# A change to a kernel

A Trainium2 kernel in Tile for eight cores. Each change is traced through the code before it is run; then its result is given, and at the end why.

## The inputs

From the reference program:

~~~python
kernel_name = 'mk_seq_preln_d1_jaxref_r8_7d34bc'
_drawn_inputs = setup_float32
def setup_float32(seed: int=0):
    np.random.seed(seed)
    _w = jnp.asarray
    def _L0_attn_setup():
        import jax, jax.numpy as jnp
        import numpy as np
        key = jax.random.key(0)
        k1, k2, k3 = jax.random.split(key, 3)
        N, S, D = (8, 256, 128)
        x = jax.random.normal(k1, (N, S, D), dtype=jnp.float32)
        std = np.sqrt(2.0 / D).astype(np.float32)
        w_lhs = jax.random.normal(k2, (1, 1, D), dtype=jnp.float32) * std
        w_rhs = jax.random.normal(k3, (1, 1, D), dtype=jnp.float32) * std
        return {'x': x, 'w_lhs': w_lhs, 'w_rhs': w_rhs}
    _L0_attn_in = _L0_attn_setup()
    def _L0_ffn_setup():
        import math
        import jax, jax.numpy as jnp
        import numpy as np
        TOP_K = 2
        _GELU_C = math.sqrt(2.0 / math.pi)
        def gelu_new(x):
            return 0.5 * x * (1.0 + jnp.tanh(_GELU_C * (x + 0.044715 * x * x * x)))
        key = jax.random.key(0)
        ks = jax.random.split(key, 6)
        B, T, C, E, H = (2, 256, 128, 8, 512)
        s_in = 1.0 / math.sqrt(C)
        s_hid = 1.0 / math.sqrt(H)
        return {'x': jax.random.normal(ks[0], (B, T, C), dtype=jnp.float32), 'router_w': jax.random.normal(ks[1], (E, C), dtype=jnp.float32) * s_in, 'w_fc': jax.random.normal(ks[2], (E, C, H), dtype=jnp.float32) * s_in, 'b_fc': jax.random.normal(ks[3], (E, H), dtype=jnp.float32) * 0.02, 'w_proj': jax.random.normal(ks[4], (E, H, C), dtype=jnp.float32) * s_hid, 'b_proj': jax.random.normal(ks[5], (E, C), dtype=jnp.float32) * 0.02}
    _L0_ffn_in = _L0_ffn_setup()
    _d = {'L0_attn_x': _L0_attn_in['x'], 'L0_attn_w_lhs': _L0_attn_in['w_lhs'], 'L0_attn_w_rhs': _L0_attn_in['w_rhs'], 'L0_ffn_router_w': _L0_ffn_in['router_w'], 'L0_ffn_w_fc': _L0_ffn_in['w_fc'], 'L0_ffn_b_fc': _L0_ffn_in['b_fc'], 'L0_ffn_w_proj': _L0_ffn_in['w_proj'], 'L0_ffn_b_proj': _L0_ffn_in['b_proj']}
    _x0 = _d['L0_attn_x']
    _d['L0_attn_x'] = jax.random.normal(jax.random.fold_in(jax.random.key(0), 1), (4, 1024, 128), dtype=_x0.dtype)
    del _x0
    return _d
def setup_float32(seed=0):
    import zlib
    import numpy as np
    out = dict(_drawn_inputs(seed))
    spreads = {}
    factors = {'L0_ffn_b_fc': 6.116, 'L0_ffn_b_proj': 4.093}
    for name, (base, spread) in spreads.items():
        noise = np.random.default_rng([zlib.crc32(name.encode()), seed]).standard_normal(out[name].shape)
        drawn = base * np.exp(spread * noise) if base else spread * noise
        out[name] = jnp.asarray(drawn.astype(out[name].dtype))
    for name, factor in factors.items():
        out[name] = (out[name] * factor).astype(out[name].dtype)
    return out
def setup_inputs():
    return {k: jnp.asarray(v).astype(jnp.bfloat16) for k, v in setup_float32(0).items()}
~~~

## The kernel

This version passes the check below.

~~~python
import concourse.bass as bass
from concourse import mybir
from concourse.masks import make_identity
F32 = mybir.dt.float32
BF = mybir.dt.bfloat16
ACT = mybir.ActivationFunctionType
ALU = mybir.AluOpType
ET = mybir.EngineType
PSUM = bass.MemoryType.PSUM
def input_shard_spec():
    return {"L0_attn_x": (("core_a", "core_b"), None, None)}
def kernel(tc, ins, outs):
    nc = tc.nc
    x = ins["L0_attn_x"]
    wl, wr = ins["L0_attn_w_lhs"], ins["L0_attn_w_rhs"]
    rw = ins["L0_ffn_router_w"]
    wfc, bfc = ins["L0_ffn_w_fc"], ins["L0_ffn_b_fc"]
    wpj, bpj = ins["L0_ffn_w_proj"], ins["L0_ffn_b_proj"]
    out = outs[0]
    with tc.tile_pool(name="sb", bufs=1) as sb, tc.tile_pool(name="wk", bufs=3) as wk, \
         tc.tile_pool(name="psA", bufs=2, space=PSUM) as psA, \
         tc.tile_pool(name="psB", bufs=2, space=PSUM) as psB, \
         tc.tile_pool(name="psC", bufs=2, space=PSUM) as psC, \
         tc.manual_schedule(engines={ET.PE, ET.Activation, ET.DVE, ET.SP, ET.Pool}):
        S = lambda shape, dt, name: sb.tile(shape, dt, name=name)
        warm = S([128, 512], BF, "warm")
        nc.vector.memset(warm[:], 0.0)
        pw0 = psA.tile([128, 512], F32, name="pw0", tag="a")
        def warmup(n, w=512):
            for _ in range(n):
                nc.tensor.matmul(pw0[:, 0:w], lhsT=warm[:, 0:128], rhs=warm[:, 0:w], start=True, stop=True)
        warmup(9)
        warmup(2, 256)
        xs = S([128, 8, 128], BF, "xs")
        nc.sync.dma_start(out=xs.rearrange("p (h j) d -> p h (j d)", h=2),
                          in_=x.rearrange("n (h p j) d -> p (n h) (j d)", h=2, p=128))
        wlr = S([128, 2], BF, "wlr")
        nc.scalar.dma_start(out=wlr[:, 0:1], in_=wl.rearrange("a b d -> d (a b)"))
        nc.scalar.dma_start(out=wlr[:, 1:2], in_=wr.rearrange("a b d -> d (a b)"))
        w1r = S([128, 8, 512], BF, "w1r")
        w1b = S([128, 8, 512], BF, "w1b")
        w1 = S([128, 8, 512], BF, "w1")
        w2 = S([128, 8, 4, 128], BF, "w2")
        wfcv = wfc.rearrange("e c h -> c e h")
        for q in range(2):
            es = slice(4 * q, 4 * q + 4)
            nc.sync.dma_start(out=w1r[:, es, :], in_=wfcv[:, es, :])
            nc.sync.dma_start(out=w1b[:, es, :], in_=wfcv[0:1, es, :].broadcast_to([128, 4, 512]))
        nc.sync.dma_start(out=w2[:], in_=wpj.rearrange("e (p j) c -> p e j c", j=4))
        rws = S([8, 128], BF, "rws")
        nc.gpsimd.dma_start(out=rws[:], in_=rw[:, :])
        bps = S([8, 128], BF, "bps")
        nc.gpsimd.dma_start(out=bps[:], in_=bpj[:, :])
        nc.scalar.preload_act_table_set("natural_log_exp_and_others")
        own = nc.vector.snap((nc.vector.partition_id() % 2) * 4)
        wrow = S([1, 2, 128], BF, "wrow")
        nc.scalar.dma_start(out=wrow[:, 0, :], in_=wl.rearrange("a b d -> a (b d)"))
        nc.scalar.dma_start(out=wrow[:, 1, :], in_=wr.rearrange("a b d -> a (b d)"))
        wprod = S([1, 128], F32, "wprod")
        wmax = S([1, 1], F32, "wmax")
        flag = S([1, 1], mybir.dt.int32, "flag")
        guard_engines = [ET.PE, ET.Activation, ET.DVE, ET.Pool, ET.SP]
        guard_regs = nc.alloc_registers("guard", engines=guard_engines)
        def guard_flag():
            nc.vector.tensor_tensor(wprod[:], wrow[:, 0, :], wrow[:, 1, :], op=ALU.mult)
            nc.vector.tensor_reduce(wmax[:], wprod[:], axis=mybir.AxisListType.X, op=ALU.max,
                                    apply_absolute_value=True)
            nc.vector.tensor_scalar(flag[:], wmax[:], 128.0, 60.0, op0=ALU.mult, op1=ALU.is_gt)
        def guard_load(*engines):
            for e in engines:
                nc.engines[e].reg_load(guard_regs[e], flag[0:1, 0:1])
        ident = S([128, 128], BF, "ident")
        make_identity(nc, ident[:])
        identf = S([128, 128], F32, "identf")
        make_identity(nc, identf[:])
        mhalf = S([128, 8], F32, "mhalf")
        nc.gpsimd.memset(mhalf[:], -0.5)
        iot = S([128, 8], F32, "iot")
        nc.gpsimd.iota(iot[:], pattern=[[1, 8]], base=0, channel_multiplier=0, allow_small_or_imprecise_dtypes=True)
        xn = S([128, 8, 130], BF, "xn")
        nc.gpsimd.memset(xn[:, :, 128:130], 1.0)
        eps = S([128, 1], F32, "eps")
        nc.gpsimd.memset(eps[:], 1e-5)
        wcol = S([128, 1], F32, "wcol")
        st = S([128, 8, 6], F32, "st")
        mv = S([128, 8, 2], F32, "mv")
        rstd = S([128, 8], F32, "rstd")
        xo = S([128, 4, 128], BF, "xo")
        kT = S([128, 8, 128], BF, "kT")
        qT = S([128, 512], BF, "qT")
        def src(k):
            off = own + k if k < 4 else (4 - own) + (k - 4)
            return xs[:, bass.ds(off, 1), :].rearrange("p a d -> p (a d)")
        def rstd_act(r, v):
            nc.scalar.activation(r, v, ACT.Ln, bias=eps[:, 0:1])
            nc.scalar.activation(r, r, ACT.Exp, scale=-0.5)
        def bn(lo, hi):
            for k in range(lo, hi):
                nc.vector.bn_stats(st[:, k, :], src(k))
        def aggr(lo, hi):
            for k in range(lo, hi):
                nc.vector.bn_aggr(mv[:, k, :], st[:, k, :])
        def norm(k):
            nc.vector.tensor_scalar(xn[:, k, 0:128], src(k), mv[:, k, 0:1], rstd[:, k:k + 1],
                                    op0=ALU.subtract, op1=ALU.mult)
        nc.gpsimd.tensor_tensor(wcol[:], wlr[:, 0:1], wlr[:, 1:2], op=ALU.mult)
        bn(0, 4)
        aggr(0, 4)
        rstd_act(rstd[:, 0:4], mv[:, 0:4, 1])
        bn(4, 7)
        pt0 = [psC.tile([128, 2, 128], BF, name=f"pt0{i}", tag="c") for i in range(2)]
        for k in range(4):
            norm(k)
            nc.tensor.transpose(pt0[k // 2][:, k % 2, :], xn[:, k, 0:128], ident[:])
            if k < 3:
                warmup(1, 128)
        warmup(2, 256)
        nc.vector.tensor_copy(kT[:, 0:2, :], pt0[0][:])
        bn(7, 8)
        nc.vector.tensor_copy(kT[:, 2:4, :], pt0[1][:])
        aggr(4, 8)
        rstd_act(rstd[:, 4:8], mv[:, 4:8, 1])
        nc.vector.tensor_scalar(qT[:], kT[:, 0:4, :].rearrange("p a b -> p (a b)"), wcol[:, 0:1], None, op0=ALU.mult)
        def other_T():
            for k in range(4, 8):
                norm(k)
            pt1 = psC.tile([128, 4, 128], BF, name="pt1", tag="c")
            for k in range(4, 8):
                nc.tensor.transpose(pt1[:, k - 4, :], xn[:, k, 0:128], ident[:])
            nc.vector.tensor_copy(kT[:, 4:8, :], pt1[:])
        ex = [S([128, 8, 256], BF, f"ex{h}") for h in range(2)]
        av01 = [psB.tile([128, 129], F32, name=f"av{h}", tag="b") for h in range(2)]
        av = {0: av01[0][:], 1: av01[1][:]}
        def scores(h, g):
            sc = psA.tile([128, 4, 256], F32, name="sc", tag="a")
            for i in range(4):
                nc.tensor.matmul(sc[:, i, :], lhsT=kT[:, 4 * g + i, :], rhs=qT[:, h * 256:(h + 1) * 256],
                                 start=True, stop=True)
            return sc
        def exps(h, g, sc, lo=0, hi=256):
            nc.scalar.activation(ex[h][:, 4 * g:4 * g + 4, lo:hi], sc[:, :, lo:hi], ACT.Exp)
        def avmm(s, g):
            for t in range(4 * g, 4 * g + 4):
                nc.tensor.matmul(av[s], lhsT=ex[s // 2][:, t, (s % 2) * 128:(s % 2) * 128 + 128],
                                 rhs=xn[:, t, 0:129], start=(t == 0), stop=(t == 7))
        x1 = S([128, 4, 128], F32, "x1")
        rl = S([128, 4], F32, "rl")
        st2 = S([128, 4, 6], F32, "st2")
        mv2 = S([128, 4, 2], F32, "mv2")
        rs2 = S([128, 4], F32, "rs2")
        xn2 = S([128, 4, 128], BF, "xn2")
        nc.gpsimd.memset(xn2[:, :, 0:1], 1.0)
        hT = S([128, 4, 128], BF, "hT")
        x1T = S([128, 4, 128], F32, "x1T")
        def recip(s):
            nc.vector.reciprocal(rl[:, s:s + 1], av[s][:, 128:129])
        def add1(s):
            nc.vector.scalar_tensor_tensor(x1[:, s, :], in0=av[s][:, 0:128], scalar=rl[:, s:s + 1],
                                           in1=src(s), op0=ALU.mult, op1=ALU.add)
        def bn2(s):
            nc.vector.bn_stats(st2[:, s, :], x1[:, s, :])
        def ag2(s):
            nc.vector.bn_aggr(mv2[:, s, :], st2[:, s, :])
        def rstd2(lo, hi):
            hs = slice(lo, hi)
            nc.gpsimd.tensor_scalar(rs2[:, hs], mv2[:, hs, 1], 1e-5, None, op0=ALU.add)
            nc.gpsimd.tensor_tensor(rs2[:, hs], rs2[:, hs], mhalf[:, hs], op=ALU.pow)
        def ln2(lo, hi):
            for s in range(lo, hi):
                nc.vector.tensor_scalar(xn2[:, s, 1:128], x1[:, s, 1:128], mv2[:, s, 0:1], rs2[:, s:s + 1],
                                        op0=ALU.subtract, op1=ALU.mult)
        def ln2T(lo, hi):
            pt = psC.tile([128, hi - lo, 128], BF, name="pt2", tag="c")
            for s in range(lo, hi):
                nc.tensor.transpose(pt[:, s - lo, :], xn2[:, s, :], ident[:])
            return pt
        def ln2Tc(lo, hi, pt):
            nc.vector.tensor_copy(hT[:, lo:hi, :], pt[:])
        rwT = S([128, 8], F32, "rwT")
        rwc = S([8, 128], F32, "rwc")
        rwm = S([8, 1], F32, "rwm")
        def router_prep():
            nc.vector.tensor_reduce(rwm[:], rws[:], axis=mybir.AxisListType.X, op=ALU.add)
            nc.vector.tensor_scalar(rwm[:], rwm[:], 1.0 / 128, None, op0=ALU.mult)
            nc.vector.tensor_scalar(rwc[:], rws[:], rwm[:, 0:1], None, op0=ALU.subtract)
        def router_prep_T():
            prw = psC.tile([128, 8], F32, name="prw", tag="c")
            nc.tensor.transpose(prw[:], rwc[:], identf[0:8, 0:8])
            nc.vector.tensor_copy(rwT[:], prw[:])
        top = S([128, 4, 8], F32, "top")
        tix = S([128, 4, 8], mybir.dt.uint32, "tix")
        tif = S([128, 4, 2], F32, "tif")
        dl = S([128, 4, 1], F32, "dl")
        th = S([128, 4, 1], F32, "th")
        hsum = S([128, 4, 8], F32, "hsum")
        hdif = S([128, 4, 8], F32, "hdif")
        r1 = S([128, 4, 8], F32, "r1")
        r2 = S([128, 4, 8], F32, "r2")
        cmb = S([128, 4, 8], F32, "cmb")
        cmbb = S([128, 4, 8], BF, "cmbb")
        acc = S([128, 4, 128], F32, "acc")
        cT = S([8, 4, 128], BF, "cT")
        lg = S([128, 4, 8], F32, "lg")
        def x1_T(lo, hi):
            pf = psC.tile([128, hi - lo, 128], F32, name="pf", tag="c")
            for s in range(lo, hi):
                nc.tensor.transpose(pf[:, s - lo, :], x1[:, s, :], identf[:])
            return pf
        def x1_Tc(lo, hi, pf):
            nc.vector.tensor_copy(x1T[:, lo:hi, :], pf[:])
        def logits(lo, hi):
            plg = psC.tile([128, hi - lo, 8], F32, name="plg", tag="c")
            for s in range(lo, hi):
                nc.tensor.matmul(plg[:, s - lo, :], lhsT=x1T[:, s, :], rhs=rwT[:], start=True, stop=True)
            return plg
        def logits_c(lo, hi, plg):
            nc.vector.tensor_copy(lg[:, lo:hi, :], plg[:])
        def router_max(lo, hi):
            hs = slice(lo, hi)
            for s in range(lo, hi):
                nc.vector.max(top[:, s, :], lg[:, s, :])
        def router_idx(lo, hi):
            hs = slice(lo, hi)
            for s in range(lo, hi):
                nc.vector.max_index(tix[:, s, :], top[:, s, :], lg[:, s, :])
            nc.vector.tensor_tensor(dl[:, hs, 0], top[:, hs, 0], top[:, hs, 1], op=ALU.subtract)
        def router_if(lo, hi):
            nc.vector.tensor_copy(tif[:, lo:hi, :], tix[:, lo:hi, 0:2])
        def router_m(lo, hi):
            hs = slice(lo, hi)
            for s in range(lo, hi):
                for q, r in ((0, r1), (1, r2)):
                    nc.vector.tensor_scalar(r[:, s, :], iot[:], tif[:, s, q:q + 1], 0.5, op0=ALU.is_equal, op1=ALU.mult)
            nc.gpsimd.tensor_tensor(hsum[:, hs, :], r1[:, hs, :], r2[:, hs, :], op=ALU.add)
            nc.gpsimd.tensor_tensor(hdif[:, hs, :], r1[:, hs, :], r2[:, hs, :], op=ALU.subtract)
        def router_dl(lo, hi):
            nc.vector.tensor_tensor(dl[:, lo:hi, 0], dl[:, lo:hi, 0], rs2[:, lo:hi], op=ALU.mult)
        def router_th(lo, hi):
            nc.scalar.activation(th[:, lo:hi, :], dl[:, lo:hi, :], ACT.Tanh, scale=0.5)
        def router_c(lo, hi):
            for s in range(lo, hi):
                nc.vector.scalar_tensor_tensor(cmb[:, s, :], in0=hdif[:, s, :], scalar=th[:, s, :], in1=hsum[:, s, :],
                                               op0=ALU.mult, op1=ALU.add)
            nc.gpsimd.tensor_copy(cmbb[:, lo:hi, :], cmb[:, lo:hi, :])
        def comb_T(lo, hi):
            pct = psC.tile([8, hi - lo, 128], BF, name="pct", tag="c")
            for s in range(lo, hi):
                nc.tensor.transpose(pct[:, s - lo, :], cmbb[:, s, :], ident[:])
            nc.vector.tensor_copy(cT[:, lo:hi, :], pct[:])
        def bias2(lo, hi, dst):
            pbp = psC.tile([128, hi - lo, 128], F32, name="pbp", tag="c")
            for s in range(lo, hi):
                nc.tensor.matmul(pbp[:, s - lo, :], lhsT=cT[:, s, :], rhs=bps[:], start=True, stop=True)
            nc.vector.tensor_tensor(dst[:, lo:hi, :], pbp[:], dst[:, lo:hi, :], op=ALU.add)
        def fold(eng, lo, hi):
            for e in range(lo, hi):
                eng.tensor_tensor(w1[:, e, :], w1r[:, e, :], w1b[:, e, :], op=ALU.subtract)
            nc.sync.dma_start(out=w1[0:1, lo:hi, :], in_=bfc[lo:hi, :].rearrange("(a e) h -> a e h", a=1))
        fold(nc.gpsimd, 2, 4)
        sc00 = scores(0, 0)
        sc10 = scores(1, 0)
        exps(0, 0, sc00)
        other_T()
        router_prep()
        fold(nc.vector, 0, 2)
        exps(1, 0, sc10)
        sc01 = scores(0, 1)
        avmm(0, 0)
        exps(0, 1, sc01, 0, 128)
        exps(0, 1, sc01, 128, 256)
        sc11 = scores(1, 1)
        exps(1, 1, sc11)
        fold(nc.gpsimd, 4, 8)
        avmm(1, 0)
        avmm(0, 1)
        recip(0)
        add1(0)
        avmm(1, 1)
        recip(1)
        bn2(0)
        add1(1)
        ag2(0)
        av23 = psA.tile([128, 2, 512], F32, name="av23", tag="a")
        av[2], av[3] = av23[:, 0, 0:129], av23[:, 1, 0:129]
        avmm(2, 0)
        pf0 = x1_T(0, 1)
        avmm(3, 0)
        router_prep_T()
        avmm(2, 1)
        avmm(3, 1)
        rstd_act(rs2[:, 0:1], mv2[:, 0:1, 1])
        nc.scalar.preload_act_table(ACT.Gelu_apprx_tanh)
        x1_Tc(0, 1, pf0)
        pl0 = logits(0, 1)
        bn2(1)
        recip(2)
        recip(3)
        ag2(1)
        logits_c(0, 1, pl0)
        ln2(0, 1)
        pt0_ = ln2T(0, 1)
        add1(2)
        router_max(0, 1)
        ln2Tc(0, 1, pt0_)
        pf1 = x1_T(1, 3)
        bn2(2)
        router_idx(0, 1)
        add1(3)
        ag2(2)
        router_if(0, 1)
        router_dl(0, 1)
        rstd2(1, 3)
        x1_Tc(1, 3, pf1)
        router_m(0, 1)
        bn2(3)
        hb = {}
        chunks = [(0, 1), (1, 2), (3, 1), (0, 2), (2, 2)]
        def ffn1(c, e):
            s0, n = chunks[c]
            p1 = psA.tile([128, 4, n * 128], F32, name="p1", tag="a")
            for j in range(4):
                nc.tensor.matmul(p1[:, j, :], lhsT=w1[:, e, j:512:4],
                                 rhs=hT[:, s0:s0 + n, :].rearrange("p a b -> p (a b)"),
                                 start=True, stop=True)
            hh = wk.tile([128, 4, n * 128], BF, name="hh")
            hb[c, e] = hh
            nc.scalar.activation(hh[:], p1[:], ACT.Gelu_apprx_tanh)
        def ffn2(c, e, out_tile):
            s0, n = chunks[c]
            hh = hb.pop((c, e))
            p2 = psB.tile([128, n, 128], F32, name="p2", tag="b")
            for i in range(n):
                for j in range(4):
                    nc.tensor.matmul(p2[:, i, :], lhsT=hh[:, j, i * 128:(i + 1) * 128], rhs=w2[:, e, j, :],
                                     start=(j == 0), stop=(j == 3))
            for i in range(n):
                s = s0 + i
                dst = out_tile[:, i, :] if e == 7 else acc[:, s, :]
                prev = x1 if e == 0 else acc
                nc.vector.scalar_tensor_tensor(dst, in0=p2[:, i, :], scalar=cmb[:, s, e:e + 1],
                                               in1=prev[:, s, :], op0=ALU.mult, op1=ALU.add)
        mine = [S([128, n, 128], BF, f"mine{c}") for c, (s0, n) in enumerate(chunks[:3])]
        every = [S([128, 8, n * 128], BF, f"every{c}") for c, (s0, n) in enumerate(chunks[:3])]
        outv = out.rearrange("n (h p j) d -> p (n h) (j d)", h=2, p=128)
        with tc.collective(replica_groups=[list(range(8))], shared_outs=[e[:] for e in every], sems=3) as cc:
            def send(c):
                cc.remote_dma_broadcast_einops(every[c][:], mine[c].rearrange("p a b -> p (a b)"),
                                               remote_sem=cc.sems[c], repeat="R p f -> S p R f")
            def recv(c):
                s0, n = chunks[c]
                cc.wait_inc(cc.sems[c], 16, acquire=[every[c][:]])
                nc.sync.dma_start(out=outv[:, :, 128 * s0:128 * (s0 + n)], in_=every[c][:])
            steps = [(c, e) for c in range(3) for e in range(8)]
            ffn1(*steps[0])
            router_th(0, 1)
            ffn1(*steps[1])
            router_c(0, 1)
            ag2(3)
            ln2(1, 2)
            for i, (c, e) in enumerate(steps):
                if i + 2 < len(steps):
                    ffn1(*steps[i + 2])
                ffn2(c, e, mine[c])
                if i == 0:
                    pl1 = logits(1, 3)
                    logits_c(1, 3, pl1)
                    ln2(2, 3)
                if i == 1:
                    router_max(1, 3)
                    rstd2(3, 4)
                if i == 2:
                    pt1_ = ln2T(1, 3)
                    ln2Tc(1, 3, pt1_)
                    router_idx(1, 3)
                if i == 3:
                    router_if(1, 3)
                    comb_T(0, 1)
                    router_dl(1, 3)
                if i == 4:
                    router_m(1, 3)
                    router_th(1, 3)
                if i == 5:
                    bias2(0, 1, acc)
                    router_c(1, 3)
                if i == 6:
                    pf3 = x1_T(3, 4)
                    x1_Tc(3, 4, pf3)
                    ln2(3, 4)
                if i == 8:
                    pl3 = logits(3, 4)
                    logits_c(3, 4, pl3)
                    comb_T(1, 3)
                if i == 9:
                    pt3_ = ln2T(3, 4)
                    ln2Tc(3, 4, pt3_)
                    router_max(3, 4)
                    bias2(1, 3, acc)
                if i == 10:
                    router_idx(3, 4)
                    router_if(3, 4)
                    router_dl(3, 4)
                    router_m(3, 4)
                if i == 11:
                    router_th(3, 4)
                if i == 12:
                    router_c(3, 4)
                if i == 13:
                    comb_T(3, 4)
                if i == 14:
                    bias2(3, 4, x1)
                    guard_flag()
                if i == 15:
                    guard_load(ET.Pool, ET.SP)
                if e == 7:
                    send(c)
                    recv(c)
        guard_load(ET.PE, ET.Activation, ET.DVE)
        def stable():
            nc.scalar.preload_act_table_set("natural_log_exp_and_others")
            mx = S([128, 4], F32, "mx")
            er = S([128, 1024], BF, "er")
            for s in range(4):
                row = psA.tile([128, 1024], F32, name="row", tag="a")
                for g in range(2):
                    nc.tensor.matmul(row[:, 512 * g:512 * g + 512], lhsT=qT[:, s * 128:(s + 1) * 128],
                                     rhs=kT[:, 4 * g:4 * g + 4, :].rearrange("p a b -> p (a b)"), start=True, stop=True)
                nc.vector.tensor_reduce(mx[:, s:s + 1], row[:], axis=mybir.AxisListType.X, op=ALU.max)
                nc.vector.tensor_scalar(mx[:, s:s + 1], mx[:, s:s + 1], -1.0, None, op0=ALU.mult)
                nc.scalar.activation(er[:], row[:], ACT.Exp, bias=mx[:, s:s + 1])
                for g in range(2):
                    pe_ = psC.tile([128, 4, 128], BF, name="pe_", tag="c")
                    for i in range(4):
                        t = 4 * g + i
                        nc.tensor.transpose(pe_[:, i, :], er[:, t * 128:(t + 1) * 128], ident[:])
                    nc.vector.tensor_copy(ex[s // 2][:, 4 * g:4 * g + 4, (s % 2) * 128:(s % 2) * 128 + 128], pe_[:])
                avs = psB.tile([128, 129], F32, name="avs", tag="b")
                av[s] = avs[:]
                avmm(s, 0)
                avmm(s, 1)
                recip(s)
                add1(s)
                bn2(s)
                ag2(s)
            rstd_act(rs2[:], mv2[:, :, 1])
            nc.scalar.preload_act_table(ACT.Gelu_apprx_tanh)
            x1_Tc(0, 4, x1_T(0, 4))
            logits_c(0, 4, logits(0, 4))
            ln2(0, 4)
            ln2Tc(0, 4, ln2T(0, 4))
            router_max(0, 4)
            router_idx(0, 4)
            router_if(0, 4)
            router_dl(0, 4)
            router_m(0, 4)
            router_th(0, 4)
            router_c(0, 4)
            comb_T(0, 4)
            bias2(0, 4, x1)
            mine_s = S([128, 4, 128], BF, "mine_s")
            every_s = S([128, 8, 512], BF, "every_s")
            with tc.collective(replica_groups=[list(range(8))], shared_outs=[every_s[:]], sems=1) as cs:
                for c in (3, 4):
                    for e in range(8):
                        ffn1(c, e)
                        ffn2(c, e, mine_s[:, chunks[c][0]:chunks[c][0] + 2, :])
                cs.remote_dma_broadcast_einops(every_s[:], mine_s.rearrange("p a b -> p (a b)"),
                                               remote_sem=cs.sems[0], repeat="R p f -> S p R f")
                cs.wait_inc(cs.sems[0], 16, acquire=[every_s[:]])
                nc.sync.dma_start(out=outv, in_=every_s[:])
        unsafe = bass.RuntimeValue.of_register_unchecked(guard_regs, min_val=0, max_val=1)
        with tc.If(unsafe != 0, preferred_fallthrough_block=False):
            stable()
~~~

## The check

Each version is built for the chip and then run in the instruction-level simulator with its race detector on. The run must end, and the outputs must be finite and agree with the reference within bounds. A version can fail by a data race, a semaphore race, a deadlock, NaN or inf, wrong values, a read of memory that it has not written, or a refusal by the build. The simulator fills memory that was never written with NaN and refuses most reads of bytes that still belong to an earlier tile. Tile gives a tile its slot at its first write; tiles of one tag take their slots in the order in which the code first writes them, while other ready work may be reordered; a deadlock over slots is found when the kernel is built.

## Change 1, to the kernel above

~~~diff
--- before.py
+++ after.py
@@ -7,6 +7,7 @@
 ALU = mybir.AluOpType
 ET = mybir.EngineType
 PSUM = bass.MemoryType.PSUM
+AXX = mybir.AxisListType.X
 def input_shard_spec():
     return {"L0_attn_x": (("core_a", "core_b"), None, None)}
 def kernel(tc, ins, outs):
@@ -31,31 +32,34 @@
                 nc.tensor.matmul(pw0[:, 0:w], lhsT=warm[:, 0:128], rhs=warm[:, 0:w], start=True, stop=True)
         warmup(9)
         warmup(2, 256)
-        xs = S([128, 8, 128], BF, "xs")
-        nc.sync.dma_start(out=xs.rearrange("p (h j) d -> p h (j d)", h=2),
-                          in_=x.rearrange("n (h p j) d -> p (n h) (j d)", h=2, p=128))
+        xs = S([128, 2, 384], BF, "xs")
+        xs3 = S([128, 2, 128], BF, "xs3")
+        xv = x.rearrange("n (h t) d -> (n h) t d", h=2)
+        nc.sync.dma_start(out=xs[:], in_=xv[:, 0:384, :].rearrange("h (p j) d -> p h (j d)", j=3))
+        for t in range(2):
+            nc.scalar.dma_start(out=xs3[64 * t:64 * t + 64], in_=xv[:, 384 + t:512:2, :].rearrange("h q d -> q h d"))
         wlr = S([128, 2], BF, "wlr")
         nc.scalar.dma_start(out=wlr[:, 0:1], in_=wl.rearrange("a b d -> d (a b)"))
         nc.scalar.dma_start(out=wlr[:, 1:2], in_=wr.rearrange("a b d -> d (a b)"))
+        nc.scalar.preload_act_table_set("natural_log_exp_and_others")
         w1r = S([128, 8, 512], BF, "w1r")
         w1b = S([128, 8, 512], BF, "w1b")
         w1 = S([128, 8, 512], BF, "w1")
         w2 = S([128, 8, 4, 128], BF, "w2")
+        bpb = S([128, 8, 128], BF, "bpb")
         wfcv = wfc.rearrange("e c h -> c e h")
         for q in range(2):
             es = slice(4 * q, 4 * q + 4)
             nc.sync.dma_start(out=w1r[:, es, :], in_=wfcv[:, es, :])
             nc.sync.dma_start(out=w1b[:, es, :], in_=wfcv[0:1, es, :].broadcast_to([128, 4, 512]))
         nc.sync.dma_start(out=w2[:], in_=wpj.rearrange("e (p j) c -> p e j c", j=4))
+        nc.sync.dma_start(out=bpb[:], in_=bpj.rearrange("(a e) c -> a e c", a=1).broadcast_to([128, 8, 128]))
         rws = S([8, 128], BF, "rws")
         nc.gpsimd.dma_start(out=rws[:], in_=rw[:, :])
-        bps = S([8, 128], BF, "bps")
-        nc.gpsimd.dma_start(out=bps[:], in_=bpj[:, :])
-        nc.scalar.preload_act_table_set("natural_log_exp_and_others")
-        own = nc.vector.snap((nc.vector.partition_id() % 2) * 4)
         wrow = S([1, 2, 128], BF, "wrow")
-        nc.scalar.dma_start(out=wrow[:, 0, :], in_=wl.rearrange("a b d -> a (b d)"))
-        nc.scalar.dma_start(out=wrow[:, 1, :], in_=wr.rearrange("a b d -> a (b d)"))
+        nc.gpsimd.dma_start(out=wrow[:, 0, :], in_=wl.rearrange("a b d -> a (b d)"))
+        nc.gpsimd.dma_start(out=wrow[:, 1, :], in_=wr.rearrange("a b d -> a (b d)"))
+        own = nc.vector.snap(nc.vector.partition_id() % 2)
         wprod = S([1, 128], F32, "wprod")
         wmax = S([1, 1], F32, "wmax")
         flag = S([1, 1], mybir.dt.int32, "flag")
@@ -63,8 +67,7 @@
         guard_regs = nc.alloc_registers("guard", engines=guard_engines)
         def guard_flag():
             nc.vector.tensor_tensor(wprod[:], wrow[:, 0, :], wrow[:, 1, :], op=ALU.mult)
-            nc.vector.tensor_reduce(wmax[:], wprod[:], axis=mybir.AxisListType.X, op=ALU.max,
-                                    apply_absolute_value=True)
+            nc.vector.tensor_reduce(wmax[:], wprod[:], axis=AXX, op=ALU.max, apply_absolute_value=True)
             nc.vector.tensor_scalar(flag[:], wmax[:], 128.0, 60.0, op0=ALU.mult, op1=ALU.is_gt)
         def guard_load(*engines):
             for e in engines:
@@ -81,16 +84,21 @@
         nc.gpsimd.memset(xn[:, :, 128:130], 1.0)
         eps = S([128, 1], F32, "eps")
         nc.gpsimd.memset(eps[:], 1e-5)
+        xn2 = S([128, 4, 128], BF, "xn2")
+        nc.gpsimd.memset(xn2[:, :, 0:1], 1.0)
         wcol = S([128, 1], F32, "wcol")
+        nc.gpsimd.tensor_tensor(wcol[:], wlr[:, 0:1], wlr[:, 1:2], op=ALU.mult)
         st = S([128, 8, 6], F32, "st")
         mv = S([128, 8, 2], F32, "mv")
         rstd = S([128, 8], F32, "rstd")
-        xo = S([128, 4, 128], BF, "xo")
         kT = S([128, 8, 128], BF, "kT")
         qT = S([128, 512], BF, "qT")
         def src(k):
-            off = own + k if k < 4 else (4 - own) + (k - 4)
-            return xs[:, bass.ds(off, 1), :].rearrange("p a d -> p (a d)")
+            half = own if k < 4 else 1 - own
+            j = k % 4
+            if j == 3:
+                return xs3[:, bass.ds(half, 1), :].rearrange("p a d -> p (a d)")
+            return xs[:, bass.ds(half, 1), 128 * j:128 * j + 128].rearrange("p a d -> p (a d)")
         def rstd_act(r, v):
             nc.scalar.activation(r, v, ACT.Ln, bias=eps[:, 0:1])
             nc.scalar.activation(r, r, ACT.Exp, scale=-0.5)
@@ -103,7 +111,6 @@
         def norm(k):
             nc.vector.tensor_scalar(xn[:, k, 0:128], src(k), mv[:, k, 0:1], rstd[:, k:k + 1],
                                     op0=ALU.subtract, op1=ALU.mult)
-        nc.gpsimd.tensor_tensor(wcol[:], wlr[:, 0:1], wlr[:, 1:2], op=ALU.mult)
         bn(0, 4)
         aggr(0, 4)
         rstd_act(rstd[:, 0:4], mv[:, 0:4, 1])
@@ -116,11 +123,13 @@
                 warmup(1, 128)
         warmup(2, 256)
         nc.vector.tensor_copy(kT[:, 0:2, :], pt0[0][:])
+        aggr(4, 7)
+        rstd_act(rstd[:, 4:7], mv[:, 4:7, 1])
+        nc.vector.tensor_copy(kT[:, 2:4, :], pt0[1][:])
         bn(7, 8)
-        nc.vector.tensor_copy(kT[:, 2:4, :], pt0[1][:])
-        aggr(4, 8)
-        rstd_act(rstd[:, 4:8], mv[:, 4:8, 1])
         nc.vector.tensor_scalar(qT[:], kT[:, 0:4, :].rearrange("p a b -> p (a b)"), wcol[:, 0:1], None, op0=ALU.mult)
+        aggr(7, 8)
+        rstd_act(rstd[:, 7:8], mv[:, 7:8, 1])
         def other_T():
             for k in range(4, 8):
                 norm(k)
@@ -148,8 +157,6 @@
         st2 = S([128, 4, 6], F32, "st2")
         mv2 = S([128, 4, 2], F32, "mv2")
         rs2 = S([128, 4], F32, "rs2")
-        xn2 = S([128, 4, 128], BF, "xn2")
-        nc.gpsimd.memset(xn2[:, :, 0:1], 1.0)
         hT = S([128, 4, 128], BF, "hT")
         x1T = S([128, 4, 128], F32, "x1T")
         def recip(s):
@@ -180,7 +187,7 @@
         rwc = S([8, 128], F32, "rwc")
         rwm = S([8, 1], F32, "rwm")
         def router_prep():
-            nc.vector.tensor_reduce(rwm[:], rws[:], axis=mybir.AxisListType.X, op=ALU.add)
+            nc.vector.tensor_reduce(rwm[:], rws[:], axis=AXX, op=ALU.add)
             nc.vector.tensor_scalar(rwm[:], rwm[:], 1.0 / 128, None, op0=ALU.mult)
             nc.vector.tensor_scalar(rwc[:], rws[:], rwm[:, 0:1], None, op0=ALU.subtract)
         def router_prep_T():
@@ -192,14 +199,14 @@
         tif = S([128, 4, 2], F32, "tif")
         dl = S([128, 4, 1], F32, "dl")
         th = S([128, 4, 1], F32, "th")
+        w12 = S([128, 4, 2], F32, "w12")
+        r1 = S([128, 4, 8], F32, "r1")
+        r2 = S([128, 4, 8], F32, "r2")
         hsum = S([128, 4, 8], F32, "hsum")
         hdif = S([128, 4, 8], F32, "hdif")
-        r1 = S([128, 4, 8], F32, "r1")
-        r2 = S([128, 4, 8], F32, "r2")
         cmb = S([128, 4, 8], F32, "cmb")
-        cmbb = S([128, 4, 8], BF, "cmbb")
         acc = S([128, 4, 128], F32, "acc")
-        cT = S([8, 4, 128], BF, "cT")
+        xb = S([128, 4, 128], F32, "xb")
         lg = S([128, 4, 8], F32, "lg")
         def x1_T(lo, hi):
             pf = psC.tile([128, hi - lo, 128], F32, name="pf", tag="c")
@@ -216,7 +223,6 @@
         def logits_c(lo, hi, plg):
             nc.vector.tensor_copy(lg[:, lo:hi, :], plg[:])
         def router_max(lo, hi):
-            hs = slice(lo, hi)
             for s in range(lo, hi):
                 nc.vector.max(top[:, s, :], lg[:, s, :])
         def router_idx(lo, hi):
@@ -226,32 +232,36 @@
             nc.vector.tensor_tensor(dl[:, hs, 0], top[:, hs, 0], top[:, hs, 1], op=ALU.subtract)
         def router_if(lo, hi):
             nc.vector.tensor_copy(tif[:, lo:hi, :], tix[:, lo:hi, 0:2])
-        def router_m(lo, hi):
-            hs = slice(lo, hi)
-            for s in range(lo, hi):
-                for q, r in ((0, r1), (1, r2)):
-                    nc.vector.tensor_scalar(r[:, s, :], iot[:], tif[:, s, q:q + 1], 0.5, op0=ALU.is_equal, op1=ALU.mult)
-            nc.gpsimd.tensor_tensor(hsum[:, hs, :], r1[:, hs, :], r2[:, hs, :], op=ALU.add)
-            nc.gpsimd.tensor_tensor(hdif[:, hs, :], r1[:, hs, :], r2[:, hs, :], op=ALU.subtract)
         def router_dl(lo, hi):
             nc.vector.tensor_tensor(dl[:, lo:hi, 0], dl[:, lo:hi, 0], rs2[:, lo:hi], op=ALU.mult)
         def router_th(lo, hi):
             nc.scalar.activation(th[:, lo:hi, :], dl[:, lo:hi, :], ACT.Tanh, scale=0.5)
+        def router_m1(s):
+            for q, r in ((0, r1), (1, r2)):
+                nc.vector.tensor_scalar(r[:, s, :], iot[:], tif[:, s, q:q + 1], 0.5, op0=ALU.is_equal, op1=ALU.mult)
+            nc.vector.tensor_tensor(hsum[:, s, :], r1[:, s, :], r2[:, s, :], op=ALU.add)
+            nc.vector.tensor_tensor(hdif[:, s, :], r1[:, s, :], r2[:, s, :], op=ALU.subtract)
+        def router_c1(s):
+            nc.vector.scalar_tensor_tensor(cmb[:, s, :], in0=hdif[:, s, :], scalar=th[:, s, :], in1=hsum[:, s, :],
+                                           op0=ALU.mult, op1=ALU.add)
+        def router_m(lo, hi):
+            hs = slice(lo, hi)
+            n = hi - lo
+            for q, r in ((0, r1), (1, r2)):
+                nc.vector.tensor_tensor(r[:, hs, :], iot[:].rearrange("p (a e) -> p a e", a=1).broadcast_to([128, n, 8]),
+                                        tif[:, hs, q:q + 1].broadcast_to([128, n, 8]), op=ALU.is_equal)
         def router_c(lo, hi):
-            for s in range(lo, hi):
-                nc.vector.scalar_tensor_tensor(cmb[:, s, :], in0=hdif[:, s, :], scalar=th[:, s, :], in1=hsum[:, s, :],
-                                               op0=ALU.mult, op1=ALU.add)
-            nc.gpsimd.tensor_copy(cmbb[:, lo:hi, :], cmb[:, lo:hi, :])
-        def comb_T(lo, hi):
-            pct = psC.tile([8, hi - lo, 128], BF, name="pct", tag="c")
-            for s in range(lo, hi):
-                nc.tensor.transpose(pct[:, s - lo, :], cmbb[:, s, :], ident[:])
-            nc.vector.tensor_copy(cT[:, lo:hi, :], pct[:])
-        def bias2(lo, hi, dst):
-            pbp = psC.tile([128, hi - lo, 128], F32, name="pbp", tag="c")
-            for s in range(lo, hi):
-                nc.tensor.matmul(pbp[:, s - lo, :], lhsT=cT[:, s, :], rhs=bps[:], start=True, stop=True)
-            nc.vector.tensor_tensor(dst[:, lo:hi, :], pbp[:], dst[:, lo:hi, :], op=ALU.add)
+            hs = slice(lo, hi)
+            n = hi - lo
+            for q, sg in ((0, 0.5), (1, -0.5)):
+                nc.vector.tensor_scalar(w12[:, hs, q:q + 1], th[:, hs, :], sg, 0.5, op0=ALU.mult, op1=ALU.add)
+            for q, r in ((0, r1), (1, r2)):
+                nc.vector.tensor_tensor(r[:, hs, :], r[:, hs, :], w12[:, hs, q:q + 1].broadcast_to([128, n, 8]), op=ALU.mult)
+            nc.vector.tensor_tensor(cmb[:, hs, :], r1[:, hs, :], r2[:, hs, :], op=ALU.add)
+        def bias2(s):
+            for e in range(8):
+                nc.gpsimd.scalar_tensor_tensor(xb[:, s, :], in0=bpb[:, e, :], scalar=cmb[:, s, e:e + 1],
+                                               in1=(x1 if e == 0 else xb)[:, s, :], op0=ALU.mult, op1=ALU.add)
         def fold(eng, lo, hi):
             for e in range(lo, hi):
                 eng.tensor_tensor(w1[:, e, :], w1r[:, e, :], w1b[:, e, :], op=ALU.subtract)
@@ -272,6 +282,7 @@
         exps(1, 1, sc11)
         fold(nc.gpsimd, 4, 8)
         avmm(1, 0)
+        router_prep_T()
         avmm(0, 1)
         recip(0)
         add1(0)
@@ -285,7 +296,6 @@
         avmm(2, 0)
         pf0 = x1_T(0, 1)
         avmm(3, 0)
-        router_prep_T()
         avmm(2, 1)
         avmm(3, 1)
         rstd_act(rs2[:, 0:1], mv2[:, 0:1, 1])
@@ -293,41 +303,38 @@
         x1_Tc(0, 1, pf0)
         pl0 = logits(0, 1)
         bn2(1)
+        ln2(0, 1)
+        pt0_ = ln2T(0, 1)
         recip(2)
         recip(3)
+        logits_c(0, 1, pl0)
+        add1(2)
+        ln2Tc(0, 1, pt0_)
+        router_max(0, 1)
+        add1(3)
+        router_idx(0, 1)
         ag2(1)
-        logits_c(0, 1, pl0)
-        ln2(0, 1)
-        pt0_ = ln2T(0, 1)
-        add1(2)
-        router_max(0, 1)
-        ln2Tc(0, 1, pt0_)
-        pf1 = x1_T(1, 3)
+        router_dl(0, 1)
+        router_if(0, 1)
+        pf1 = x1_T(1, 4)
         bn2(2)
-        router_idx(0, 1)
-        add1(3)
+        router_m1(0)
+        bn2(3)
+        x1_Tc(1, 4, pf1)
         ag2(2)
-        router_if(0, 1)
-        router_dl(0, 1)
-        rstd2(1, 3)
-        x1_Tc(1, 3, pf1)
-        router_m(0, 1)
-        bn2(3)
+        ag2(3)
+        rstd2(1, 4)
         hb = {}
-        chunks = [(0, 1), (1, 2), (3, 1), (0, 2), (2, 2)]
-        def ffn1(c, e):
-            s0, n = chunks[c]
+        def ffn1(s0, n, e):
             p1 = psA.tile([128, 4, n * 128], F32, name="p1", tag="a")
             for j in range(4):
-                nc.tensor.matmul(p1[:, j, :], lhsT=w1[:, e, j:512:4],
-                                 rhs=hT[:, s0:s0 + n, :].rearrange("p a b -> p (a b)"),
+                nc.tensor.matmul(p1[:, j, :], lhsT=w1[:, e, j:512:4], rhs=hT[:, s0:s0 + n, :].rearrange("p a b -> p (a b)"),
                                  start=True, stop=True)
             hh = wk.tile([128, 4, n * 128], BF, name="hh")
-            hb[c, e] = hh
+            hb[s0, e] = hh
             nc.scalar.activation(hh[:], p1[:], ACT.Gelu_apprx_tanh)
-        def ffn2(c, e, out_tile):
-            s0, n = chunks[c]
-            hh = hb.pop((c, e))
+        def ffn2(s0, n, e, dst):
+            hh = hb.pop((s0, e))
             p2 = psB.tile([128, n, 128], F32, name="p2", tag="b")
             for i in range(n):
                 for j in range(4):
@@ -335,85 +342,77 @@
                                      start=(j == 0), stop=(j == 3))
             for i in range(n):
                 s = s0 + i
-                dst = out_tile[:, i, :] if e == 7 else acc[:, s, :]
-                prev = x1 if e == 0 else acc
-                nc.vector.scalar_tensor_tensor(dst, in0=p2[:, i, :], scalar=cmb[:, s, e:e + 1],
-                                               in1=prev[:, s, :], op0=ALU.mult, op1=ALU.add)
-        mine = [S([128, n, 128], BF, f"mine{c}") for c, (s0, n) in enumerate(chunks[:3])]
-        every = [S([128, 8, n * 128], BF, f"every{c}") for c, (s0, n) in enumerate(chunks[:3])]
-        outv = out.rearrange("n (h p j) d -> p (n h) (j d)", h=2, p=128)
+                if e == 0:
+                    nc.vector.tensor_scalar(acc[:, s, :], p2[:, i, :], cmb[:, s, e:e + 1], None, op0=ALU.mult)
+                    continue
+                nc.vector.scalar_tensor_tensor(dst[i] if e == 7 else acc[:, s, :], in0=p2[:, i, :],
+                                               scalar=cmb[:, s, e:e + 1], in1=acc[:, s, :], op0=ALU.mult, op1=ALU.add)
+                if e == 6:
+                    nc.vector.tensor_tensor(acc[:, s, :], acc[:, s, :], xb[:, s, :], op=ALU.add)
+        ov = out.rearrange("n (h t) d -> (n h) t d", h=2)
+        ov012 = ov[:, 0:384, :].rearrange("r (p j) d -> p r (j d)", j=3)
+        mine = [S([128, n * 128], BF, f"mine{c}") for c, n in enumerate((2, 1, 1))]
+        every = [S([128, 8, 256], BF, "every0"), S([128, 8, 128], BF, "every1"), S([64, 8, 2, 128], BF, "every2")]
+        final = [mine[0][:, 0:128], mine[0][:, 128:256], mine[1][:], mine[2][:]]
         with tc.collective(replica_groups=[list(range(8))], shared_outs=[e[:] for e in every], sems=3) as cc:
-            def send(c):
-                cc.remote_dma_broadcast_einops(every[c][:], mine[c].rearrange("p a b -> p (a b)"),
-                                               remote_sem=cc.sems[c], repeat="R p f -> S p R f")
-            def recv(c):
-                s0, n = chunks[c]
+            def exchange(c):
+                if c < 2:
+                    cc.remote_dma_broadcast_einops(every[c][:], mine[c][:], remote_sem=cc.sems[c], repeat="R p f -> S p R f")
+                else:
+                    cc.remote_dma_broadcast_einops(every[c][:], mine[c][:], remote_sem=cc.sems[c],
+                                                   repeat="R (t q) f -> S q R t f", sizes={"t": 2})
                 cc.wait_inc(cc.sems[c], 16, acquire=[every[c][:]])
-                nc.sync.dma_start(out=outv[:, :, 128 * s0:128 * (s0 + n)], in_=every[c][:])
-            steps = [(c, e) for c in range(3) for e in range(8)]
-            ffn1(*steps[0])
+                if c == 0:
+                    nc.sync.dma_start(out=ov012[:, :, 0:256], in_=every[c][:])
+                elif c == 1:
+                    nc.sync.dma_start(out=ov012[:, :, 256:384], in_=every[c][:])
+                else:
+                    nc.sync.dma_start(out=ov[:, 384:512, :].rearrange("r (q t) d -> q r (t d)", t=2),
+                                      in_=every[c].rearrange("q r t d -> q r (t d)"))
+            steps = [(s, e) for s in range(4) for e in range(8)]
+            ffn1(0, 1, 0)
             router_th(0, 1)
-            ffn1(*steps[1])
-            router_c(0, 1)
-            ag2(3)
-            ln2(1, 2)
-            for i, (c, e) in enumerate(steps):
+            ffn1(0, 1, 1)
+            router_c1(0)
+            for i, (s, e) in enumerate(steps):
                 if i + 2 < len(steps):
-                    ffn1(*steps[i + 2])
-                ffn2(c, e, mine[c])
+                    ffn1(steps[i + 2][0], 1, steps[i + 2][1])
+                ffn2(s, 1, e, [final[s]])
                 if i == 0:
-                    pl1 = logits(1, 3)
-                    logits_c(1, 3, pl1)
+                    pl1 = logits(1, 4)
+                    logits_c(1, 4, pl1)
+                    ln2(1, 2)
+                if i == 1:
+                    router_max(1, 4)
                     ln2(2, 3)
-                if i == 1:
-                    router_max(1, 3)
-                    rstd2(3, 4)
                 if i == 2:
-                    pt1_ = ln2T(1, 3)
-                    ln2Tc(1, 3, pt1_)
-                    router_idx(1, 3)
+                    ln2(3, 4)
+                    bias2(0)
                 if i == 3:
-                    router_if(1, 3)
-                    comb_T(0, 1)
-                    router_dl(1, 3)
+                    pt1_ = ln2T(1, 4)
+                    ln2Tc(1, 4, pt1_)
                 if i == 4:
-                    router_m(1, 3)
-                    router_th(1, 3)
+                    router_idx(1, 4)
+                    router_if(1, 4)
+                    router_dl(1, 4)
                 if i == 5:
-                    bias2(0, 1, acc)
-                    router_c(1, 3)
+                    router_m(1, 4)
+                    router_th(1, 4)
                 if i == 6:
-                    pf3 = x1_T(3, 4)
-                    x1_Tc(3, 4, pf3)
-                    ln2(3, 4)
+                    router_c(1, 4)
                 if i == 8:
-                    pl3 = logits(3, 4)
-                    logits_c(3, 4, pl3)
-                    comb_T(1, 3)
-                if i == 9:
-                    pt3_ = ln2T(3, 4)
-                    ln2Tc(3, 4, pt3_)
-                    router_max(3, 4)
-                    bias2(1, 3, acc)
-                if i == 10:
-                    router_idx(3, 4)
-                    router_if(3, 4)
-                    router_dl(3, 4)
-                    router_m(3, 4)
-                if i == 11:
-                    router_th(3, 4)
+                    bias2(1)
                 if i == 12:
-                    router_c(3, 4)
-                if i == 13:
-                    comb_T(3, 4)
-                if i == 14:
-                    bias2(3, 4, x1)
                     guard_flag()
                 if i == 15:
+                    exchange(0)
+                    bias2(2)
+                    bias2(3)
+                if i == 23:
+                    exchange(1)
                     guard_load(ET.Pool, ET.SP)
-                if e == 7:
-                    send(c)
-                    recv(c)
+                if i == 31:
+                    exchange(2)
         guard_load(ET.PE, ET.Activation, ET.DVE)
         def stable():
             nc.scalar.preload_act_table_set("natural_log_exp_and_others")
@@ -424,7 +423,7 @@
                 for g in range(2):
                     nc.tensor.matmul(row[:, 512 * g:512 * g + 512], lhsT=qT[:, s * 128:(s + 1) * 128],
                                      rhs=kT[:, 4 * g:4 * g + 4, :].rearrange("p a b -> p (a b)"), start=True, stop=True)
-                nc.vector.tensor_reduce(mx[:, s:s + 1], row[:], axis=mybir.AxisListType.X, op=ALU.max)
+                nc.vector.tensor_reduce(mx[:, s:s + 1], row[:], axis=AXX, op=ALU.max)
                 nc.vector.tensor_scalar(mx[:, s:s + 1], mx[:, s:s + 1], -1.0, None, op0=ALU.mult)
                 nc.scalar.activation(er[:], row[:], ACT.Exp, bias=mx[:, s:s + 1])
                 for g in range(2):
@@ -454,19 +453,22 @@
             router_m(0, 4)
             router_th(0, 4)
             router_c(0, 4)
-            comb_T(0, 4)
-            bias2(0, 4, x1)
+            for s in range(4):
+                bias2(s)
             mine_s = S([128, 4, 128], BF, "mine_s")
             every_s = S([128, 8, 512], BF, "every_s")
             with tc.collective(replica_groups=[list(range(8))], shared_outs=[every_s[:]], sems=1) as cs:
-                for c in (3, 4):
+                for s0 in (0, 2):
                     for e in range(8):
-                        ffn1(c, e)
-                        ffn2(c, e, mine_s[:, chunks[c][0]:chunks[c][0] + 2, :])
+                        ffn1(s0, 2, e)
+                        ffn2(s0, 2, e, [mine_s[:, s0, :], mine_s[:, s0 + 1, :]])
                 cs.remote_dma_broadcast_einops(every_s[:], mine_s.rearrange("p a b -> p (a b)"),
                                                remote_sem=cs.sems[0], repeat="R p f -> S p R f")
                 cs.wait_inc(cs.sems[0], 16, acquire=[every_s[:]])
-                nc.sync.dma_start(out=outv, in_=every_s[:])
+                nc.sync.dma_start(out=ov012, in_=every_s[:, :, 0:384])
+                for t in range(2):
+                    nc.sync.dma_start(out=ov[:, 384 + t:512:2, :].rearrange("r q d -> q r d"),
+                                      in_=every_s[64 * t:64 * t + 64, :, 384:512])
         unsafe = bass.RuntimeValue.of_register_unchecked(guard_regs, min_val=0, max_val=1)
         with tc.If(unsafe != 0, preferred_fallthrough_block=False):
             stable()
~~~

### Trace

1. Hunks in order.
 - `AXX`: an alias only.
 - Inputs: `xs` is now [128,2,384], loaded by SP. New `xs3` [128,2,128] is loaded by two ACT-queue DMAs into partitions 0-63 and 64-127. The table preload moves up, `bpb` is added, `bps` is dropped, `wrow` goes to the Pool queue, and `own` is 0/1.
 - Constants: the `xn2` memset and `wcol` move up. `xo` is gone. `src` is re-indexed.
 - Statistics: aggr/rstd are split into 4:7 and 7:8.
 - Router: `w12` and `xb` are added, `cT` and `cmbb` removed. There are new `router_m1`, `router_c1`, `router_m`, `router_c`, and a Pool `bias2`.
 - Middle: `router_prep_T` moves up, and tag "c" tiles cover (1,4).
 - FFN: keys are (s0, e), n=1 in the main path. `acc` starts without x1, and `xb` is added at e == 6.
 - Exchange: three sends with 2, 1 and 1 token tiles, the last through `every2` [64,8,2,128]. The fallback follows.

2. Input layout. Two halves of 512 tokens come from `"n (h t) d -> (n h) t d"` with one sequence per core. `xv[:, 0:384, :]` with j=3 gives p=128, shape [128,2,384], 768 bytes contiguous per half, matching `xs`. For `xs3`, `384 + t:512:2` holds 64 tokens, so partition 64t+q holds token 384+2q+t. Dim 0 of each destination is plain partitions. All 128 rows are written by the pair t=0,1 before any tracked read.

3. `src`: own core 0 gives half 0 for k<4 and `1 - own` = 1 beyond; core 1 swaps them. j=3 reads `xs3`; j=2 reads columns 256:384, the last of the row. Every index is in bounds. Could the new token order upset attention? Keys and values use the same `xn[:, k]`, softmax is permutation-invariant over keys, and queries and the residual use the same `src(s)`. That leaves only the output mapping.

4. Early statistics. DVE runs bn(0..6), aggr(4,7), bn(7), aggr(7). Each `mv` row follows its `st` row. `rstd[:, 4:7]` and `rstd[:, 7:8]` are written by ACT before `other_T` calls `norm(4..7)`. `wcol` reads `wlr`, whose DMAs are issued above it. The `xn2` column 0 memset precedes every transpose of `xn2`.

5. Tag "c", two slots. First writes go pt00→0, pt01→1, pt1→0, prw→1, pf0→0, pl0→1, pt0_→0, pf1→1. prw needs the pt01 copy, done before qT. Its input `rwc` comes from `router_prep`, earlier on DVE, and its copy stands before `recip(0)`. Could pt0_ stall PE while DVE waits for PE? It needs `x1_Tc(0, 1, pf0)`, first on DVE, and `ln2(0, 1)`, which needs only rs2[0] and mv2[0]. pf1 needs `logits_c` and `add1(3)`, both before `x1_Tc(1, 4, pf1)` in DVE's order. No cycle appears. pf1 is 3·128·4 = 1536 bytes, one bank.

6. Tag "a": pw0→0, sc00→1, sc10→0, sc01→1, sc11→0, av23→1, then p1 for e=0→0 and e=1→1. The second p1 needs `add1(2)` and `add1(3)`, already earlier on DVE. Slot size stays 4 KiB: 4 banks here plus 2 + 2 for the others make 8. At step i, `hh` for i, i+1, i+2 are live, matching `bufs=3`.

7. Moved `ag2`: bn2(1), bn2(2), bn2(3) precede ag2(1), ag2(2), ag2(3), and `rstd2(1, 4)` follows all of them. `ln2(1, 2)` at i=0 waits on Pool for rs2; Pool's preceding work (fold 4:8) waits on no later DVE instruction.

8. Loop trips.
 - i=0: logits(1,4) reads x1T rows 1-3, already copied. DVE's accumulate needs cmb[0] from `router_c1(0)`, after `router_th(0, 1)`, emitted earlier.
 - i=3: `ln2T(1, 4)` reads rows normalised at i=0,1,2.
 - i=6: ffn1 for (1,0) reads hT[1], written at i=3; `router_c(1, 4)` follows th from i=5.
 - i=8: the first use of cmb[1].
 - i=31: ffn2(3,7) writes `mine[2]`.

9. `xb` before its read? The e==6 steps are 6, 14, 22, 30; bias2(0), (1), (2), (3) are emitted at 2, 8, 15, 15. Each precedes its reader, and each reads a cmb row already written. In bias2, e=0 reads x1 and later e read xb. The sum is x1 + Σ cmb·bias; acc holds Σ cmb·p2 for e=0..6, plus xb, plus e=7 into the bf16 output. The total equals the old one. In the fallback all four bias2 calls come before any ffn2.

10. New operands. `bias2` has SBUF operands only on Pool, so the ban on PSUM is respected: bpb, cmb, x1 and xb are all SBUF. The Trainium skill does not say that Pool lacks this two-operation form. In `router_m`, iot becomes [128,1,8] broadcast to [128,n,8], and tif [128,n,1] broadcasts to 8. Shapes agree and all inputs start at partition 0.

11. Router arithmetic. Masks are 1/0; w12 is 0.5·th+0.5 and −0.5·th+0.5 with th = tanh(dl/2), i.e. sigmoid(dl) and its complement. The row-0 form 0.5(m1+m2)+th·0.5(m1−m2) is the same.

12. Exchanges 0 and 1. `mine[0]` columns 0:128 are written at i=7 and 128:256 at i=15, before `exchange(0)` at 15. `mine[1]` is complete at 23. `every0` [128,8,256] goes to `ov012[:, :, 0:256]`, tokens 3p and 3p+1; `every1` to token 3p+2. If the wait holds Pool, bias2(2) is late, but other cores' sends need only steps up to 15, so no core waits on a later step of a peer.

13. Exchange 2: `"R (t q) f -> S q R t f"` places partition 64t+q at [q, R, t]. The output `"r (q t) d -> q r (t d)"` maps [q, r, t] to token 384+2q+t, matching step 2. Does the split of partitions in one transfer mis-address? The skill warns that a plain SBUF-side DMA pattern stepping partitions in a later dim does so. Here a remote helper receives the pattern together with `sizes={"t": 2}`; its lowering is not printed. The expected count stays 16 from 8 senders, two each, compatible with one increment per 64-partition half. No printed line shows a failing lowering.

14. Guard. `flag` is made at i=12 and loaded on SP and Pool at 23, on the others after the loop. `wrow` is written by Pool-queue DMAs. Weight products near 0.1 times 128 stay far below 60, so `stable` is skipped. Its output writes still use the matching permutation.

15. Space: `bpb`, `xb` and larger `every` add about 6 KiB per partition while bps, cT, xo and cmbb leave; the large weights total 32 KiB. No pressure against about 208 KiB.

16. Weighing: no ordering, slot or arithmetic fault follows from the printed lines. The riskiest access is the half-partition remote send, whose index mapping is closed by the `"r (q t) d -> q r (t d)"` store, with its lowering unseen. Second is the Pool scalar_tensor_tensor. The forecast is a pass.

Verdict before the run: it passes the check (chance of passing: 76 in 100).

### Result

The version was refused by the build.

~~~text
ValueError: I-455: Engine Pool is invalid for TensorScalarPtr instruction. Must be DVE. A scalar_tensor_tensor runs only on the Vector engine (DVE), and the compiler refuses the program. Use nc.vector.scalar_tensor_tensor
~~~

## Trying a fix

The build refuses `nc.gpsimd.scalar_tensor_tensor`: the message calls it a TensorScalarPtr instruction on Engine Pool and says that it must be on DVE. The only such call is in the new `bias2`, which issues it for e = 0 to 7 over SBUF operands `bpb`, `cmb`, `x1` and `xb`. The change set it off by replacing the matmul form of the bias with this Pool chain. The main path calls it four times and `stable` four more, all through this one definition. The other `scalar_tensor_tensor` calls are already on `nc.vector`. A repair can supply the same chain on an engine that has the form. Moving the call itself covers both paths, keeps `bpb` and `xb`, and needs no extra tile or split into two Pool operations.

~~~diff
--- before.py
+++ after.py
@@ -261,5 +261,5 @@
         def bias2(s):
             for e in range(8):
-                nc.gpsimd.scalar_tensor_tensor(xb[:, s, :], in0=bpb[:, e, :], scalar=cmb[:, s, e:e + 1],
+                nc.vector.scalar_tensor_tensor(xb[:, s, :], in0=bpb[:, e, :], scalar=cmb[:, s, e:e + 1],
                                                in1=(x1 if e == 0 else xb)[:, s, :], op0=ALU.mult, op1=ALU.add)
         def fold(eng, lo, hi):
~~~

The eight operations per token tile now use the engine that the message asks for. `bias2` stands at i = 2, 8, 15 and 15, after each `cmb` row is made and before the e == 6 reads at 6, 14, 22 and 30, so DVE's order serves them and no slot is added. The build stopped early, so a later fault may be hidden, chiefly in the split-partition broadcast into `every2`. That leaves a pass likely. Chance of passing: 77 in 100.

The patched version passed the check.

The pass confirms that the engine of `bias2` was what the build refused and, in the simulator only, not on a chip, that the rest of the change on the main path runs, the send into `every2` included. The fallback `stable` is built but skipped for these inputs, so the pass says nothing about the values it would give. The patch cures the fault for the check and adds no wait. It gives up the change's placement of the bias chain on Pool: 8 more operations per token tile stand in DVE's queue. `bpb`, `xb` and the addition at e == 6 stay, and no other line needs the same repair.

## Why change 1 failed

The deciding rule comes from the message: a `scalar_tensor_tensor` is built for the Vector engine alone. Shapes, slots and order play no part in it. The kernel before the change kept to the rule: `bias2` was a matmul followed by an `nc.vector.tensor_tensor`, and `add1`, `router_c` and `ffn2` issued their `scalar_tensor_tensor` on `nc.vector`. Its Pool calls on two tensors, in `router_m`, `fold`, `rstd2` and for `wcol`, were `tensor_tensor`, which the build accepts there.

On a chip. The build refuses this version, so no program exists and nothing reaches a chip.

The trace in hindsight. Step 10 went wrong. It checked that the operands of `bias2` are all in SBUF, which meets the PSUM ban, and then took the lack of a known prohibition as permission for the instruction itself. Step 16 ranked this call second among the risks and still forecast a pass.

The printed code gave a warning. In the kernel before the change, the printed compute calls on `nc.gpsimd` are `tensor_tensor`, `tensor_scalar`, `tensor_copy`, `memset` and `iota`, while every `scalar_tensor_tensor` stands on `nc.vector`. The changed call was the first of its kind on that engine.

Step 12 allowed that the wait might hold Pool. By default `cc.wait_inc` executes nothing and holds no engine, so `bias2(2)` would not have been late on that account.

Step 13 left the lowering of the split-partition send unseen. The patched version keeps that send unchanged and passes, so the check finds no fault in it. The count of 16 does not come from the two 64-partition halves: in any such push each sender adds 2 to every receiver's semaphore, so exchanges 0 and 1 wait for 16 as well.

To carry over. When a change issues an instruction on an engine where no printed line issued that kind before, check the engine's legality for that instruction as well as the memory of its operands. A `scalar_tensor_tensor` moved to Pool is refused, while the `tensor_tensor` calls that this kernel issues there build.
